# A change to a kernel

A Trainium2 kernel in Tile. Each change is traced through the code before it is run; then its result is given, and at the end why.

## The inputs

From the reference program:

~~~python
kernel_name = 'mk_decoder_preln_d1_seqx_r4_af1ab0'
~~~

The reference program's inputs, by name, type and shape:

~~~text
x: float32 [2, 512, 1024]
ctx_4096: float32 [2, 1024, 1024]
L0_attn_w_qkv: float32 [1536, 1024]
L0_attn_b_qkv: float32 [1536]
L0_attn_w_o: float32 [1024, 1024]
L0_attn_b_o: float32 [1024]
L0_xattn_x1_scale: float32 [1]
L0_xattn_x1_zp: float32 [1]
L0_xattn_x2_scale: float32 [1]
L0_xattn_x2_zp: float32 [1]
L0_ffn_W_org: float32 [1024, 1024]
L0_ffn_lora_down: float32 [8, 1024, 64]
L0_ffn_lora_up: float32 [8, 64, 1024]
L0_ffn_lora_keys: float32 [8, 128]
L0_ffn_Wq: float32 [128, 1024]
~~~

## The kernel

This version passes the check below. Parts that the changes do not touch are left out, as marked.

~~~python
import math
from contextlib import ExitStack
import concourse.bass as bass
import concourse.tile as tile
from concourse import mybir
from concourse.masks import make_identity
from concourse._compat import with_exitstack
F32 = mybir.dt.float32
BF16 = mybir.dt.bfloat16
AF = mybir.ActivationFunctionType
ALU = mybir.AluOpType
AX = mybir.AxisListType
P = 128
B, S, D = 2, 512, 1024
NH, NKV, HD = 32, 8, 32
CTX = 1024
E, R = 8, 64
KD = 128
NT = S // P
NK = D // P
NC = NH * HD // P
KV = NKV * HD
EPS = 1e-5
QMIN, QMAX = 0.0, 255.0
ROUND = 1.5 * 2.0**23
MASKED = -1e20
# ... lines 27 to 33 stand in the diff
NS = 3
QUERIES = ((3,), (2,), (1, 0))
# ... lines 36 to 42 stand in the diff
        self.parts = []
    def latest(self, part, engine=None):
        p0, p1, f0, f1 = part
        return max(
            (
                e[4]
                for e in self.parts
                if e[0] < p1 and p0 < e[1] and e[2] < f1 and f0 < e[3] and e[5] != engine
            ),
            default=0.0,
        )
    def last(self):
        return max((e[4] for e in self.parts), default=0.0)
    def add(self, part, us, engine):
        p0, p1, f0, f1 = part
        self.parts = [
            e
            for e in self.parts
            if not (p0 <= e[0] and e[1] <= p1 and f0 <= e[2] and e[3] <= f1 and e[4] <= us)
        ]
        self.parts.append((p0, p1, f0, f1, us, engine))
def _free(ap):
    n = 1
    for _, size in ap.ap[1:]:
        n *= size
    return n
def _part(ap):
    step, rows = ap.ap[0]
    width = 1 + sum((size - 1) * stride for stride, size in ap.ap[1:])
    row, col = divmod(ap.offset, step) if step else (0, ap.offset)
    return row, row + rows, col, col + width
class Clocks:
    SMALL = 0.22
    FIXED = {"BNStats": 0.60, "BNStatsAggregate": 0.24, "StreamShuffle": 0.76, "Reciprocal": 0.25}
    def __init__(self, nc):
        self.nc = nc
        self.seen = 0
        self.at = {"PE": 0.0, "DVE": 0.0, "Activation": 0.0, "Pool": 0.0, "DMA": 0.0}
        self.written = {}
        self.read = {}
        self.before = {}
        self.slots = {}
        self.used = {}
        self.tile_size = None
    def tile(self, group, bufs, name):
        slots = self.slots.setdefault(group, [])
        self.catch_up()
        if len(slots) == bufs:
            old = min(slots, key=lambda n: self.used.get(n, 1 << 60))
            slots.remove(old)
            self.before[name] = old
        slots.append(name)
        self.written[name], self.read[name] = Regions(), Regions()
    def when(self, ap):
        self.catch_up()
        return self.written[ap.name].latest(_part(ap))
    def now(self, engine):
        self.catch_up()
        return self.at[engine]
    def catch_up(self):
        instructions = self.nc.cur_bb.bb.instructions
        while self.seen < len(instructions):
            self.add(instructions[self.seen])
            self.seen += 1
    def add(self, ins):
        kind = type(ins).__name__[4:]
        engine = str(ins.engine).split(".")[-1]
        if not kind or kind in ("RegisterMove", "TileManualSchedule") or not ins.outs:
            return
        dma = kind == "DMACopy"
# ... lines 113 to 171 left out
        self.log(ins, engine, names, start)
    def log(self, *_):
# ... lines 174 to 195 left out
):
# ... lines 197 to 209 left out
    class Pool:
        def __init__(self, of, name, bufs):
            self.of, self.name, self.bufs = of, name, bufs
        def tile(self, shape, dtype, tag=None, bufs=None, name=None):
            more = {} if bufs is None else {"bufs": bufs}
            t = self.of.tile(shape, dtype, tag=tag, name=name, **more)
            clocks.tile((self.name, tag), bufs or self.bufs, t.name)
            return t
    def pool(name, bufs, on=stack, **kw):
        return Pool(on.enter_context(tc.tile_pool(name=name, bufs=bufs, **kw)), name, bufs)
# ... lines 220 to 225 left out
    small = pool("small", 2)
# ... lines 227 to 229 left out
    qtp = pool("qt", QBUFS, attn)
# ... lines 231 to 240 left out
    xt = [xres.tile([P, D], F32, tag=f"x{t}", name=f"x0_{t}") for t in range(NT)]
# ... lines 242 to 266 left out
    for i in range(2):
        m = constant([P, NT, 4, 32], f"terms{i}", BF16)
        nc.gpsimd.memset(m, 0.0)
        terms.append(m)
    def load_tiles(src, name, cols, per, width, where):
        rows = src.shape[0]
        tiles = []
        for j in range(rows // P // per):
# ... lines 275 to 278 left out
            tiles.append(w)
# ... lines 280 to 283 left out
    def ring_a(shape, name, dtype=F32):
        return ring.tile(shape, dtype, tag="a", bufs=4, name=name)
    def ring_b(shape, name, dtype=F32):
        return ring.tile(shape, dtype, tag="b", bufs=8, name=name)
# ... lines 288 to 302 left out
    def moments(src, name):
        st = small.tile([P, 2, 6], F32, tag="bnst", bufs=4, name=f"st_{name}")
        for h in range(2):
            nc.vector.bn_stats(st[:, h, :], src[:, h * 512 : (h + 1) * 512])
        mv = small.tile([P, 2], F32, tag="mv", bufs=4, name=f"mv_{name}")
        nc.vector.bn_aggr(mv, st.rearrange("p a b -> p (a b)"))
        rstd = small.tile([P, 1], F32, tag="rstd", bufs=4, name=f"rstd_{name}")
# ... lines 310 to 314 left out
    def transpose_f32(dst, t, src, name):
        for g in range(NK // 4):
# ... lines 317 to 325 left out
    def finish(key, made=()):
        done[key] = when(made)
    def ready(key):
        return key in done and done[key] <= clocks.now("PE") + 0.1
    lanes = {}
    LEAD = 0.6
    class Hop:
        def __init__(self, engine, fn, needs=tuple, can=None, key=None, made=tuple):
            self.engine, self.fn, self.needs, self.can = engine, fn, needs, can
            self.key, self.made = key, made
        def go(self):
            self.fn()
            if self.key:
                finish(self.key, self.made())
    def lane(name, *hops):
        lanes.setdefault(name, []).extend(hops)
    def take(name):
        hop = lanes[name].pop(0)
        if not lanes[name]:
            del lanes[name]
        hop.go()
    def dispatch(lead=LEAD):
        going = True
        while going:
            going = False
            pe = clocks.now("PE")
            for name in sorted(lanes):
                hop = lanes[name][0]
                mine = clocks.at[hop.engine]
                if mine > pe + lead or (hop.can and not hop.can()):
                    continue
                if when(hop.needs()) > max(mine, pe) + 0.1:
                    continue
                take(name)
                going = True
                break
    def force(key):
        while key not in done:
            name = next(n for n in sorted(lanes) if any(h.key == key for h in lanes[n]))
            hop = lanes[name][0]
            if hop.can and not hop.can():
                name = next(n for n in sorted(lanes) if not lanes[n][0].can or lanes[n][0].can())
            take(name)
    queue = []
    credit = [0.0]
    at = [0.0]
    last_resort = [iter(())]
    weighted = [0]
    attended = [0]
    def step():
        i = next((i for i, (key, _) in enumerate(queue) if may_start(key)), 0)
        queue.insert(0, queue.pop(i))
        key, gen = queue[0]
        begun.add(key)
        try:
            us = next(gen)
            if us is None:
                return False
            credit[0] -= us
            dispatch()
        except StopIteration:
            queue.pop(0)
            finish(key)
        return True
    begun = set()
    q_live = [0]
    def may_start(key):
        if key == "post":
            return attended[0] >= NC - 1
        if key in begun:
            return True
        if key[0] == "values" and not ready(("vT", 0, 1) if key[1] == 0 else ("vT", 1, 0)):
            return False
        return all(k in done for k in after(key)) and q_live[0] + new_tiles(key) <= QBUFS
    def after(key):
# ... lines 401 to 407 stand in the diff
    def new_tiles(key):
        if key[0] == "first":
            return 6
        return 0 if key[0] != "second" or key[1] == "k" else 1 if key[1] == "v" else 2
    def any_may():
        return any(may_start(key) for key, _ in queue)
    def fill(us):
        credit[0] += us
        while credit[0] > 0 and any_may():
            if not step():
                credit[0] = min(credit[0], 3.0)
                break
    def hold(us):
        while clocks.now("PE") + 0.45 < us:
            if not (any_may() and step()) and next(last_resort[0], None) is None:
                break
    def need(key):
        while key not in done:
            if any(hop.key == key for hops in lanes.values() for hop in hops):
                force(key)
            else:
                step()
    def minus_(out_, a_, b_):
        nc.vector.tensor_tensor(out_, a_, b_, ALU.subtract)
    free = [False]
    xn_free = [2]
    a1_free = [2]
    def take_xn():
        assert xn_free[0] > 0
        xn_free[0] -= 1
    def give_xn():
        xn_free[0] += 1
    swap = [i ^ 1 for i in range(32)]
    xT, kTs, vs, qTs, wo = {}, {}, {}, {}, []
    def rotate(dst, src, bias_col, key):
        name = "_".join(map(str, key))
        bias = bqk_sb[:, bias_col : bias_col + 1]
        bias_swapped = bsw_sb[:, bias_col : bias_col + 1]
        sh = []
        def first():
            sh.append(rope.tile([P, S], F32, tag="sh", name=f"sh_{name}"))
            nc.vector.stream_shuffle(sh[0], src, swap)
        def second():
            nc.vector.scalar_tensor_tensor(sh[0], sh[0], bias_swapped, sin_sb, ALU.add, ALU.mult)
        def third():
            nc.vector.scalar_tensor_tensor(dst, src, bias, cos_sb, ALU.add, ALU.mult)
        def fourth():
            nc.vector.tensor_tensor(dst, dst, sh[0], ALU.add)
        lane(
            (0, "rope"),
            Hop("DVE", first, lambda: [src]),
            Hop("DVE", second),
            Hop("DVE", third),
            Hop("DVE", fourth, key=key, made=lambda: [dst]),
        )
    LOW, HIGH = slice(0, NK // 2), slice(NK // 2, NK)
    WHOLE = slice(0, S)
    COLUMNS = ("k", 0, 1, "v", 2, 3)
    left, right = {}, {}
    vT = {}
    def new_q(name):
        assert q_live[0] < QBUFS
        q_live[0] += 1
        return qtp.tile([P, S], F32, tag="qT", name=name)
    def place(col, b, half):
        if col == "k":
            if b not in kTs:
                kTs[b] = kvp.tile([P, 2, S], F32, tag="kT", name=f"kT{b}")
            return kTs[b][:, half, :]
        if col == "v":
            if b not in vs:
                vs[b] = kvp.tile([P, NT, KV], F32, tag="v", name=f"v{b}")
# ... lines 480 to 494 left out
    def add(col, dst, ps, other, key, bias=None, in_mm=True):
# ... lines 496 to 502 left out
        if in_mm:
            unread.append(key)
        lane((0, "rope"), Hop("DVE", piece, lambda: [ps, other], key=key, made=lambda: [dst]))
    def quarter(ps, weight, xs_, part=WHOLE):
        n = NK // 2
# ... lines 508 to 516 left out
    def g_kept(c, part=WHOLE, bank=None):
        ps = mm([P, S], f"pj_{c}_1") if bank is None else bank
        yield from quarter(ps, left[c][:, LOW, :], xT[0][0], part)
        src, dst = ps[:, part], place(c, 1, 0)[:, part]
        key = ("kept", c, part.start)
        if bank is None:
            unread.append(key)
# ... lines 524 to 527 left out
    def g_first(c, part=WHOLE, bank=None):
        ps = mm([P, S], f"pj_{c}_2") if bank is None else bank
        yield from quarter(ps, left[c][:, HIGH, :], xT[0][1], part)
        last = part.stop == S
        key = ("vT", 0, 0) if c == "v" and last else ("C11", c, part.start)
        dst = place(c, 0, 0)
        add(c, dst[:, part], ps[:, part], place(c, 1, 0)[:, part], key, 0, bank is None)
        if last:
            complete(c, 0, 0, dst)
    def g_second(c):
# ... lines 538 to 541 left out
        yield from quarter(ps, t2[c], x_sums[0])
        finish(("P6", c))
        add(c, both, ps, both, ("U2", c))
        if c == COLUMNS[-1]:
# ... lines 546 to 549 left out
        yield from quarter(ps, left[c][:, LOW, :], xT[1][0])
# ... lines 551 to 553 left out
        yield from quarter(ps, right[c][:, HIGH, :], xT[0][1])
# ... lines 555 to 557 left out
    def g_third(cols):
        for c in cols:
# ... lines 560 to 562 left out
            yield from quarter(ps, right[c][:, LOW, :], xT[0][0])
# ... lines 564 to 567 left out
            yield from quarter(ps, left[c][:, HIGH, :], xT[1][1])
# ... lines 569 to 572 left out
        for c in cols:
            if isinstance(c, int):
                for _ in range(2):
# ... lines 576 to 578 left out
                    wo.append(wo_k)
    def g_values(b, halves_):
        banks = []
        for half in halves_:
            force(("vT", b, half) if not (b and half) else ("U7", "v"))
            src = place("v", b, half)
            ps = mm([P, NT, P], f"tv{b}_{half}")
            for t in range(NT):
                nc.tensor.transpose(ps[:, t, :], src[:, t * P : (t + 1) * P], ident)
                yield 0.11
            banks.append(ps)
# ... lines 590 to 594 left out
    def weight_sums(c):
        i = COLUMNS.index(c)
        low, high = left[c][:, LOW, :], left[c][:, HIGH, :]
        other_low, other_high = right[c][:, LOW, :], right[c][:, HIGH, :]
        def second():
            if not t2s:
                take_xn()
                t2s.append(xnp.tile([P, 2, NK // 2, P], F32, tag="xn", name="t2"))
# ... lines 603 to 606 left out
        may = lambda: xn_free[0] > 0 if i == 0 else i == 1 or ("P6", COLUMNS[i - 2]) in done
        lane(
            (3, "T"),
            Hop("Pool", lambda: of_pool(low, other_low, low), lambda: [low, other_low], key=("T", c, 1)),
            Hop("Pool", second, lambda: [other_high], may, ("T", c, 2), lambda: [t2[c]]),
# ... lines 612 to 617 left out
    def sums_of_x():
        n = NK // 2
        oT[0] = act.tile([P, NC, S], F32, tag="act", name="oT0")
        x_sums.append(oT[0][:, NC - n :, :])
# ... lines 622 to 663 left out
    def of_column(weight):
        of = weight.rearrange("(c p) n -> p c n", p=P)
        def load(dst, n, part=slice(0, NK)):
# ... lines 667 to 669 left out
    for i, col in enumerate("kv"):
        left[col] = ring_a([P, NK, P], f"w{col}0")
        right[col] = ring_a([P, NK, P], f"w{col}1")
    for c in range(4):
        left[c] = ring_b([P, NK, P], f"wq{c}")
        right[c] = ring_b([P, NK, P], f"wq{c + 4}")
# ... lines 676 to 690 left out
    x1_raw = act.tile([P, NT, D], F32, tag="act", name="x1_raw")
    for t in range(NT):
        load_x(x1_raw[:, t, :], NT + t)
# ... lines 694 to 703 left out
    keys_sb = constant([P, E], "keys_sb")
# ... lines 705 to 712 left out
    def halves(tile_):
        return [tile_[:, : NK // 2, :], tile_[:, NK // 2 :, :]]
    xT[0] = halves(act.tile([P, NK, S], F32, tag="act", name="xT0"))
    xn0 = []
    def norm_x0(t):
        xn0.append(xnp.tile([P, D], F32, tag="xn", name=f"xn_a{t}"))
# ... lines 719 to 729 left out
    def first_kv(part):
        for half, gen in ((0, g_kept), (1, g_first)):
# ... lines 732 to 741 left out
    x1_moments = [moments(x1_raw[:, t, :], f"a{NT + t}") for t in range(2)]
# ... lines 743 to 747 left out
    x1_moments += [moments(x1_raw[:, t, :], f"a{NT + t}") for t in range(2, NT)]
    bo_sb = load_bo("bo0")
    def among(a, b, n_a, n_b):
        gens = [(a, n_a), (b, n_b)]
        while gens:
# ... lines 753 to 758 left out
            else:
                gens.append((gen, n))
    xT[1] = [act.tile([P, NK // 2, S], F32, tag="half", name=f"xT1_{h}") for h in range(2)]
    def g_x1(ts):
        for t in ts:
            yield from transpose_f32(xT[1], t, x1_raw[:, t, :], f"a{NT + t}")
# ... lines 765 to 768 left out
    run(among(g_first(0), g_x1(range(NT // 2)), 1, 4))
# ... lines 770 to 774 left out
    def bias_lane(b, x_tiles, load):
        got = []
        def begin():
            take_xn()
            got.append(load())
        def add(t):
            add_bo(x_tiles[t], got[0])
            if t == NT - 1:
                give_xn()
        lane((4, "bias"), Hop("Activation", begin, can=lambda: xn_free[0] > 0))
        for t in range(NT):
            lane(
                (4, "bias"),
                Hop("DVE", lambda t=t: add(t), lambda t=t: [got[0], x_tiles[t]], key=("bias", b, t)),
            )
    inv_s = constant([P, 2], "inv_s")
    nc.vector.reciprocal(inv_s[:, 0:1], qp_sb[:, 0:1])
    nc.vector.reciprocal(inv_s[:, 1:2], qp_sb[:, 2:3])
    z_off = constant([P, 2], "z_off")
    for w in range(2):
        nc.vector.tensor_scalar(
            z_off[:, w : w + 1], qp_sb[:, 2 * w + 1 : 2 * w + 2], -1.0, HALF, ALU.mult, ALU.add
        )
    s12 = constant([P, 1], "s12")
    nc.vector.tensor_tensor(s12, qp_sb[:, 0:1], qp_sb[:, 2:3], ALU.mult)
    zs = constant([P, 2], "zs")
    nc.vector.tensor_scalar(zs, z_off, s12, None, ALU.mult)
    zz = constant([P, 1], "zz")
    nc.vector.tensor_scalar(zz, z_off[:, 0:1], zs[:, 1:2], float(CTX), ALU.mult, ALU.mult)
    scale = 1.0 / math.sqrt(HD)
    stats, mT, pts, oT = {}, {}, {}, {}
    last_sc = [None]
    def sc_free():
        clocks.catch_up()
        return clocks.read[last_sc[0].name].last() if last_sc[0] is not None else 0.0
    def row(s):
        return slice(32 * s, 32 * s + 32)
    def scores(g, j):
        b, c = divmod(g, NC)
        if g not in stats:
            stats[g] = small.tile([P, NT, 4, 2], F32, tag="stats", name=f"stats{g}")
        sc = ps_sc.tile([P, 4, S], F32, tag="sc", name=f"sc{g}_{j}")
        parts = []
        at_col = 0
        for t in QUERIES[j]:
            klen = (t + 1) * P
            part = slice(at_col, at_col + klen)
            at_col += klen
            parts.append((t, klen, part))
            for s in range(4):
                nc.tensor.matmul(
                    sc[:, s, part],
                    qTs[b, c][row(s), t * P : (t + 1) * P],
                    kTs[b][row(s), c // 4, :klen],
                    start=True,
                    stop=True,
                )
        last_sc[0] = sc
        for s in range(4):
            for t, klen, part in parts:
                ms = msp.tile([P, S], F32, tag="ms", name=f"ms{g}_{t}_{s}")
                least = stats[g][:, t, s, 0:1]
                nc.vector.tensor_tensor_reduce(
                    out=ms[:, :klen],
                    in0=sc[:, s, part],
                    in1=mask[:, S - klen :],
                    scale=-scale,
                    scalar=BIG,
                    op0=ALU.add,
                    op1=ALU.min,
                    accum_out=least,
                )
                nc.scalar.activation(
                    ms[:, :klen],
                    ms[:, :klen],
                    AF.Exp,
                    bias=least,
                    scale=-1.0,
                    accum_out=stats[g][:, t, s, 1:2],
                )
# ... lines 855 to 862 stand in the diff
        nc.vector.tensor_tensor(ratio, ratio, total, ALU.mult)
        nc.vector.tensor_scalar(ratio, ratio, 1.0, None, ALU.subtract)
        nc.gpsimd.tensor_tensor(least, least, ratio, ALU.subtract)
        nc.gpsimd.tensor_scalar(least, least, 1.0 / scale, None, ALU.mult)
        term = terms[g % 2]
        nc.gpsimd.tensor_copy(term[:, :, :, 0], least)
        nc.gpsimd.tensor_tensor(least, least, term[:, :, :, 0], ALU.subtract)
        nc.gpsimd.tensor_copy(term[:, :, :, 1], least)
        nc.gpsimd.tensor_tensor(term[:, :, :, 2], least, term[:, :, :, 1], ALU.subtract)
    def turn_terms(g):
        ps = mm([P, NT, P], f"tm{g}", BF16)
        for t in range(NT):
            nc.tensor.transpose(
                ps[:, t, :], terms[g % 2][:, t, :, :].rearrange("p a b -> p (a b)"), identb
            )
        mT[g] = rows.tile([P, S], BF16, tag="mT", name=f"mT{g}")
        nc.scalar.copy(mT[g], ps.rearrange("p a b -> p (a b)"))
    def weights(g, j):
        b, c = divmod(g, NC)
        sc = ps_sc.tile([P, 4, S], F32, tag="sc", name=f"st{g}_{j}")
        parts = []
        n = 0
        for kb in KEYS[j]:
            parts.append((kb, slice(n, n + S - kb * P)))
            n += S - kb * P
        for kb, part in parts:
            for s in range(4):
                nc.tensor.matmul(
                    sc[:, s, part],
                    kTs[b][row(s), c // 4, kb * P : (kb + 1) * P],
                    qTs[b, c][row(s), kb * P :],
                    start=True,
                    stop=False,
                )
            for s in range(4):
                nc.tensor.matmul(
                    sc[:, s, part],
                    onesb[32 * s : 32 * s + 3, :],
                    mT[g][32 * s : 32 * s + 3, kb * P :],
                    start=False,
                    stop=True,
                )
        last_sc[0] = sc
        pt = ptp.tile([P, 4, n], F32, tag=f"pt{j}", name=f"pt{g}_{j}")
        nc.scalar.activation(pt, sc[:, :, :n], AF.Exp, scale=scale)
        for kb, part in parts:
            diagonal = pt[:, :, part.start : part.start + P]
            nc.gpsimd.affine_select(
                out=diagonal,
                in_=diagonal,
                compare_op=ALU.is_ge,
                fill=0.0,
                base=0,
                pattern=[[0, 4], [1, P]],
                channel_multiplier=-1,
            )
        pts[g, j] = pt, parts
        weighted[0] += j == NS - 1
        q_live[0] -= j == NS - 1
    def attend(g):
        b, c = divmod(g, NC)
        pv = ps_pv.tile([P, S], F32, tag="pv", name=f"pv{g}")
        for j in range(NS):
            pt, parts = pts.pop((g, j))
            for kb, part in parts:
                for s in range(4):
                    h = 4 * (c // 4) + s
                    nc.tensor.matmul(
                        pv[row(s), kb * P :],
                        vs[b][:, kb, h * HD : (h + 1) * HD],
                        pt[:, s, part],
                        start=(kb == 0),
                        stop=(kb == NT - 1),
# ... lines 936 to 942 left out
    def load_ctx(b, bufs, dst, release):
        width = bufs[0].shape[-1]
        parts = [(k, c) for k in range(CTX // P) for c in range(0, D, width)]
        n = len(parts)
        def load(i):
            if i < n:
                k, c = parts[i]
                nc.sync.dma_start(bufs[i % len(bufs)], cx[b][k * P : (k + 1) * P, c : c + width])
        def scaled(i):
            r = bufs[i % len(bufs)]
            nc.scalar.activation(r, r, AF.Identity, bias=qp_sb[:, 3:4], scale=inv_s[:, 1:2])
        def bounded(i):
            r = bufs[i % len(bufs)]
            nc.vector.tensor_scalar(r, r, QMIN, QMAX, ALU.max, ALU.min)
        def rounded(i):
            k, c = parts[i]
            nc.vector.tensor_scalar(
                q2_of(b, k)[:, c : c + width],
                bufs[i % len(bufs)],
# ... lines 962 to 966 left out
        def positive(i):
            r = bufs[i % len(bufs)]
            nc.scalar.activation(r, r, AF.Relu, bias=qp_sb[:, 3:4], scale=inv_s[:, 1:2])
        def limited(i):
            r = bufs[i % len(bufs)]
            nc.vector.tensor_scalar(r, r, QMAX, ROUND, ALU.min, ALU.add)
        def rounded_by_act(i):
            k, c = parts[i]
            nc.scalar.activation(
                q2_of(b, k)[:, c : c + width], bufs[i % len(bufs)], AF.Identity, bias=minus
            )
        made = lambda i: [q2_of(b, parts[i][0])]
        raw = lambda i: [bufs[i % len(bufs)]]
        for i in range(len(bufs)):
            load(i)
        for i in range(n):
            name = (3, "ctx", i % len(bufs))
            last = {"key": ("q2", b, i), "made": lambda i=i: made(i)}
            can = lambda i=i: dst(parts[i][0])
            follow = lambda i=i: (load(i + len(bufs)), release() if i + len(bufs) >= n else None)
# ... lines 987 to 1031 left out
    def quantize_rows(b, t):
# ... lines 1033 to 1037 left out
        def multipliers(for_act):
            mean, rstd = got["m"]
            nc.vector.tensor_scalar(rstd, rstd, inv_s[:, 0:1], None, ALU.mult)
            off = got["off"] = small.tile([P, 1], F32, tag="off", bufs=4, name=f"off_{name}")
# ... lines 1042 to 1049 left out
        def new_a():
            a1_free[0] -= 1
            a1[b, t] = small.tile([P, D], BF16, tag="a1", name=f"a1_{name}")
            got["t"] = small.tile([P, 1], F32, tag="total", bufs=NT, name=f"total_{name}")
# ... lines 1054 to 1069 left out
        def rounded_by_act():
            new_a()
            nc.scalar.activation(a1[b, t], got["x"], AF.Identity, bias=minus, accum_out=got["t"])
            give_xn()
        def corrected():
            total = got["t"]
            nc.vector.tensor_scalar(total, total, zs[:, 1:2], zz, ALU.mult, ALU.add)
            nc.vector.scalar_tensor_tensor(xi, xi, total, corr[b], ALU.add, ALU.add)
        of = lambda *keys: lambda: [got[k] if k != "m" else got["m"][1] for k in keys]
        can_x = lambda: xn_free[0] > 0
        can_a = lambda: a1_free[0] > 0
        key = {"key": ("a1", b, t), "made": lambda: [a1[b, t]]}
        hops = [Hop("DVE", begin, lambda: [xi], lambda: ("bias", b, t) in done)]
        if free[0]:
            hops += [
                Hop("DVE", lambda: multipliers(True), of("m")),
                Hop("Activation", scaled_by_act, of("off"), can_x),
                Hop("DVE", limited, of("x")),
                Hop("Activation", rounded_by_act, of("x"), can_a, **key),
            ]
        else:
            hops += [
                Hop("DVE", lambda: multipliers(False), of("m")),
                Hop("DVE", scaled, of("off"), can_x),
                Hop("DVE", bounded),
                Hop("DVE", rounded, tuple, can_a, **key),
                Hop("Activation", totalled, lambda: [a1[b, t]]),
            ]
        hops.append(
            Hop("DVE", corrected, lambda: [got["t"], corr[b]], lambda: ("cs", b) in done, ("fixed", b, t))
        )
        lane((2, "rows", b, t), *hops)
    def g_turn_a(b, t):
        force(("a1", b, t))
        if b not in q1T:
            q1T[b] = act.tile([P, NK, S], BF16, tag="half", name=f"q1T{b}")
        ps = mm([P, NK, P], f"ta{b}_{t}", BF16)
        for k in range(NK):
            nc.tensor.transpose(ps[:, k, :], a1[b, t][:, k * P : (k + 1) * P], identb)
            yield 0.06
        evacuate(q1T[b][:, :, t * P : (t + 1) * P], ps)
        a1_free[0] += 1
    x3 = {}
    def norm_rows(b, t):
        got = {}
        def begin():
            got["m"] = moments(xs[b][t], f"c{b}_{t}")
        def end():
            take_xn()
            x3[b, t] = xnp.tile([P, D], F32, tag="xn", name=f"xn_c{b}_{t}")
            normal(x3[b, t], xs[b][t], *got["m"])
        lane(
            (1, "norm", b, t),
            Hop("DVE", begin, lambda: [xs[b][t]], lambda: ("fixed", b, t) in done),
            Hop(
                "DVE",
                end,
                lambda: [got["m"][1]],
                lambda: xn_free[0] > 0,
                ("x3", b, t),
                lambda: [x3[b, t]],
            ),
        )
    xsum = []
    def g_turn_x(b, t):
        force(("x3", b, t))
        if b not in x3T:
            x3T[b] = act.tile([P, NK, S], F32, tag="act", name=f"x3T{b}")
        yield from transpose_f32(halves(x3T[b]), t, x3.pop((b, t)), f"c{b}_{t}")
        give_xn()
# ... lines 1140 to 1146 stand in the diff
    kscale = 1.0 / (S * math.sqrt(KD))
    def g_route(wqf):
        psq = mm([P, B], "psq")
# ... lines 1150 to 1156 stand in the diff
            nc.vector.tensor_scalar(qrep, onesb, qcol[:, b : b + 1], None, ALU.mult)
            coefs[b] = qrep
    def g_route2():
        for b in range(B):
# ... lines 1161 to 1174 stand in the diff
                nc.vector.tensor_scalar(
                    coef[half, :], pairs[half, :, e], rden[half, :], None, ALU.mult
                )
            coefs[b] = coef
    tail = {}
    tiles = range(NT)
    units = []
    w = {}
    def unit(key, deps, fn):
        units.append((key, deps, fn))
    def load(key, deps, fn, chunks):
        def run():
            w[key[0]] = fn()
            made[key] = lambda: [w[key[0]](k) for k in range(chunks)]
            return iter(())
        unit(key, deps, run)
    made = {}
    def all_of(name, b):
        return [(name, b, t, h) for t in tiles for h in range(2)]
    def W(b, t, h):
        yield from g_tokens(b, t, h, [(oT[b][:, k, :], wo[k]) for k in range(NC)], "wo", "")
        if h:
            quantize_rows(b, t)
    def C(b, t):
        for h in range(2):
            yield from g_tokens(
                b, t, h, [(q1T[b][:, k, :], q2_of(b, k)) for k in range(NK)], "ct", "ctx"
            )
        norm_rows(b, t)
    sums = {}
    def right_sums(quarter, shape, n, name):
        made = {}
        def of(t, k):
            return made[t][k // 2][:, k % 2, :]
        def two(t):
            made[t] = [tail["t"](shape, f"{name}{t}_{i}") for i in range((n + 1) // 2)]
        def first(k):
            if k == 0:
                two(1)
            minus_(of(1, k), quarter(0, 1, k), quarter(0, 0, k))
        def second(k):
            if k == 0:
                two(2)
            minus_(of(2, k), quarter(1, 1, k), of(1, k))
        def third(k):
            minus_(quarter(0, 1, k), quarter(1, 1, k), quarter(0, 1, k))
        def fourth(k):
            if k == 0:
                two(4)
            minus_(of(4, k), quarter(1, 0, k), of(2, k))
        makers = [[lambda k=k, f=f: f(k) for k in range(n)] for f in (first, second, third, fourth)]
        return makers, lambda t: lambda k: of(t, k)
    PAUSE = 0.0
    def by_quarters(product, a_, b_, s_, t_, more, add, hooks=(), late_third=False, ps2=None):
        hooks = dict(hooks)
        def then(n):
            for fn in hooks.get(n, ()):
                fn()
        banks = range(len(more))
        def add_all(i, j, srcs, first=False):
            for h in banks:
                add(i, j, h, srcs[h], first)
        def gather(ps):
            for h in banks:
                nc.vector.tensor_tensor(more[h], more[h], ps[h], ALU.add)
        if ps2:
            add_all(0, 0, ps2, True)
            then(0)
        else:
            then(0)
            ps = yield from product(2, a_(0, 1), b_(1, 0))
# ... lines 1246 to 1248 left out
        ps = yield from product(1, a_(0, 0), b_(0, 0))
# ... lines 1250 to 1254 left out
        ps = yield from product(5, s_[0], t_(1))
# ... lines 1256 to 1260 left out
        ps = yield from product(6, s_[1], t_(2))
# ... lines 1262 to 1267 left out
        def third():
            ps = yield from product(3, s_[0], b_(1, 1))
# ... lines 1270 to 1272 left out
        def seventh():
            ps = yield from product(7, s_[-1], b_(0, 1))
# ... lines 1275 to 1279 left out
        for p in (seventh, third) if late_third else (third, seventh):
            yield from p()
        ps = yield from product(4, a_(1, 1), t_(4))
# ... lines 1283 to 1289 left out
    def rows_product(name, b):
        def product(p, l, r):
            n = NK // 2
# ... lines 1293 to 1301 left out
    def rows_by_quarters(name, b, lhs, weight, t_, hooks, ps2=None):
        n = NK // 2
# ... lines 1304 to 1313 left out
        yield from by_quarters(product, a_, b_, s_, t_, [more[:, i, :] for i in range(2)], add, hooks, ps2=ps2)
    sums = {}
    def store(b, t, cols):
        i = b * NT + t
        nc.sync.dma_start(out[i * P : (i + 1) * P, cols], xs[b][t][:, cols])
    def hidden_by_quarters():
        n = NK // 2
# ... lines 1321 to 1332 left out
        def add(i, j, h, src, first):
# ... lines 1334 to 1336 left out
            coef = coefs[i][:, 2 * j + h : 2 * j + h + 1]
            if first:
                nc.scalar.activation(dst, src, AF.Copy, scale=coef)
            else:
                nc.vector.scalar_tensor_tensor(dst, src, coef, dst, ALU.mult, ALU.add)
# ... lines 1342 to 1348 left out
        yield from by_quarters(product, a_, b_, s_, t_, [more[:, i, :] for i in range(2)], add)
    def up_by_quarters():
        n = NE // 2
# ... lines 1352 to 1382 left out
        yield from by_quarters(
            product, a_, b_, s_, t_, more, add, {0: [sums_right], 2: [sums_left]}, True
        )
    def chain_units(b, w_keys):
        unit(("cs", b), [("q2", b, i) for i in range(CTX // P)], lambda: g_columns(b))
        made["cs", b] = lambda: [corr[b]]
        for t in tiles:
            part = slice(t * P, (t + 1) * P)
            unit(("A", b, t), [("a1", b, t)], lambda t=t: g_turn_a(b, t))
            made["A", b, t] = lambda p=part: [q1T[b][:, k, p] for k in range(NK)]
            unit(("C", b, t), [("A", b, t), ("cs", b)], lambda t=t: C(b, t))
            unit(("X", b, t), [("x3", b, t)] + w_keys, lambda t=t: g_turn_x(b, t))
            made["X", b, t] = lambda p=part: [x3T[b][:, k, p] for k in range(NK)]
    def W_first(b, t):
        ps = [mm([P, 512], f"wo{b}_{t}_{h}") for h in range(2)]
        for k in range(NC):
            while attended[0] <= k or k >= len(wo):
                yield None
            for h in range(2):
                nc.tensor.matmul(
                    ps[h],
                    oT[b][:, k, t * P : (t + 1) * P],
                    wo[k][:, h * 512 : (h + 1) * 512],
                    start=(k == 0),
                    stop=(k == NC - 1),
                )
                yield 0.86
        for h in range(2):
            xh = xs[b][t][:, h * 512 : (h + 1) * 512]
            nc.vector.tensor_tensor(xh, xh, ps[h], ALU.add)
        quantize_rows(b, t)
    def w_units(b):
        unit(("W", b, 0, 0), [], lambda: W_first(b, 0))
        unit(("W", b, 0, 1), [("W", b, 0, 0)], lambda: iter(()))
        for t in tiles[1:]:
            for h in range(2):
                unit(("W", b, t, h), [], lambda t=t, h=h: W(b, t, h))
    def g_post():
        while units:
            for i, (key, deps, fn) in enumerate(units):
                if all(ready(d) for d in deps):
                    break
            else:
                if not free[0]:
                    yield None
                    continue
                i = soonest()
                key, deps, fn = units[i]
                for d in deps:
                    force(d)
            units.pop(i)
            yield from run_unit(key, fn)
    def soonest():
        while True:
            could = [
                (max(done[d] for d in deps), i)
                for i, (_, deps, _) in enumerate(units)
                if all(d in done for d in deps)
            ]
            if could:
                return min(could)[1]
            before = sum(len(hops) for hops in lanes.values())
            dispatch(1e3)
            if sum(len(hops) for hops in lanes.values()) == before:
                take(sorted(lanes)[0])
    SMALL = ("A", "C", "X", "cs", "S", "R1", "R2", "qf", "down")
    def run_unit(key, fn):
        for us in fn():
            if us != PAUSE:
                yield us
                continue
            small_ones = True
            while small_ones:
                small_ones = False
                for i, (other, deps, other_fn) in enumerate(units):
                    if other[0] in SMALL and all(ready(d) for d in deps):
                        units.pop(i)
                        yield from run_unit(other, other_fn)
                        small_ones = True
                        break
# ... lines 1463 to 1479 stand in the diff
    q2_tiles = {}
    def q2_of(b, k):
        if (b, k // 2) not in q2_tiles:
            q2_tiles[b, k // 2] = (ring_a if b == 0 else tail["q2"])(
                [P, 2, D], f"q2_{b}_{k // 2}", BF16
            )
        return q2_tiles[b, k // 2][:, k % 2, :]
    def place_of(b):
        if b:
            return lambda k: True
        return lambda k: ("third", k // 4) in done
    fill(3.0)
    credit[0] = 0.0
    last = B * NC
    second_product = []
    def second():
        second_product.extend(
            (
                yield from rows_product("wo", 1)(
                    2, oT[1][:, : NK // 2, :256], lambda k: wo[k][:, :512]
                )
            )
        )
    beside = second()
    slots = sum(SLOT_S) + sum(SLOT_T)
    rate = FILL_1 / (NC * slots + SLOT_S[0] + SLOT_T[0] + SLOT_S[1] + SLOT_T[1])
    for g in range(last + 1):
        for j in range(NS):
            at[0] = g + j / NS
            if g == last:
                last_resort[0] = beside
            if g == NC + 1 and j == 2:
                rate = FILL_2 / ((NC - 1) * slots + SLOT_S[2] + SLOT_T[2])
            if g < last:
                if j == 0:
                    need(("q", g))
                    if g == NC // 2:
                        need(("k", 0, 1))
                    if g == NC:
                        need(("k", 1, 0))
                    if g == NC + NC // 2:
                        need(("k", 1, 1))
                scores(g, j)
            if j == 1 and g > 1:
                if g - 2 == NC // 2:
                    for key in [("second", c) for c in COLUMNS] + [("values", 0)]:
                        need(key)
                if g - 2 == NC:
                    for key in [("third", i) for i in range(3)] + [("values", 1)]:
                        need(key)
                hold(when([pts[g - 2, n][0] for n in range(NS)]))
                attend(g - 2)
            fill(rate * SLOT_S[j])
            now_kb = (g - 2, NS - 1) if j == 0 else (g - 1, j - 1)
            if now_kb[0] >= 0:
                hold(max(sc_free(), when([mT[now_kb[0]]])))
                weights(*now_kb)
            dispatch()
            if j == 0 and g:
                hold(when([terms[(g - 1) % 2]]))
                turn_terms(g - 1)
            fill(rate * SLOT_T[j])
            hold(sc_free())
        if g < last:
            split(g)
        if g == 2:
            bias_lane(0, xt, lambda: bo_sb)
            def begin_ctx0():
                take_xn()
# ... lines 1549 to 1552 left out
        if g == NC - 1:
# ... lines 1554 to 1556 left out
            queue.append(("post", g_post()))
# ... lines 1558 to 1569 left out
    def in_tail(tag, bufs):
        return lambda shape, name, dtype=F32: tailp.tile(shape, dtype, tag=tag, bufs=bufs, name=name)
# ... lines 1572 to 1577 left out
    for t in range(NT):
        xi = tail_x([P, D], f"x1_{t}")
        load_x(xi, NT + t)
        xs[1].append(xi)
    half = NK // 2
# ... lines 1583 to 1608 left out
    load(("qf",), [("C", 0, t) for t in tiles], lambda: load_rows(wqfT, "wqf", ring_a), NK)
    load(("down",), [("R1",)], lambda: load_rows(down, "down", ring_a), NK)
# ... lines 1611 to 1616 left out
    def org_rows(i):
        for k in range(i * NK // 2, (i + 1) * NK // 2):
            wk_ = ring_b([P, D], f"worg{k}")
            nc.sync.dma_start(wk_, worgT[k * P : (k + 1) * P, :])
            org.append(wk_)
    org = []
    org_sums = []
    def output_by_quarters():
# ... lines 1625 to 1633 left out
        yield from rows_by_quarters("wo", 1, oT[1], lambda k: wo[k], wo_t, hooks, second_product)
    def base_unit(b):
        hooks = {}
        if b == 0:
            of = quarters_of(lambda k: org[k])
            makers, t_ = right_sums(of, [P, 2, 512], NK // 2, "tb")
            org_sums.append(t_)
            sums_lane(makers, "tb", lambda k: [org[k], org[NK // 2 + k]])
# ... lines 1642 to 1647 left out
        yield from rows_by_quarters("wb", b, x3T[b], lambda k: org[k], org_sums[0], hooks)
    def up_unit():
        yield from up_by_quarters()
    def hidden_unit():
        w["up"] = load_rows(up, "up", ring_b)
        yield from hidden_by_quarters()
    def g_sums():
        for b in range(B):
            for h in range(2):
                key = {"key": ("xsum",), "made": lambda: [xsum[0]]} if b and h else {}
                lane(
                    (5, "xsum"),
# ... lines 1660 to 1662 left out
    unit(("S",), [("X", b, t) for b in range(B) for t in tiles], g_sums)
    unit(("R1",), [("xsum",), ("qf",)], lambda: g_route(w["qf"]))
    made["R1",] = lambda: [coefs[b] for b in range(B)]
    unit(("R2",), [("R1",)], g_route2)
    made["R2",] = lambda: [coefs[b] for b in range(B)]
    unit(("W", 1), [("C", 0, t) for t in tiles] + all_of("W", 0), output_by_quarters)
    unit(("B", 0), [("W", 1)] + [("X", 0, t) for t in tiles], lambda: base_unit(0))
    unit(("B", 1), [("B", 0)] + [("X", 1, t) for t in tiles], lambda: base_unit(1))
    unit(("H",), [("B", 1), ("R2",), ("down",)], hidden_unit)
    unit(("U",), [("H",)], up_unit)
    queue.append(("post", g_post()))
    while queue:
        step()
_OUTS = [((B * S, D), "float32")]
def _layout(i):
# ... lines 1678 to 1689 left out
    given = {
        "x": np.asarray(i["x"]).reshape(B * S, D),
# ... lines 1692 to 1702 left out
        "down": np.asarray(i["L0_ffn_lora_down"]).transpose(1, 0, 2).reshape(D, E * R),
        "up": np.asarray(i["L0_ffn_lora_up"]).reshape(E * R, D),
# ... lines 1705 to 1710 left out
def kernel(**inputs):
# ... lines 1712 to 1714 left out
    from concourse import mybir as _mybir
    from concourse.bass_utils import run_bass_kernel_spmd as _run
# ... lines 1717 to 1719 left out
    for name, a in arrays.items():
        args.append(nc.dram_tensor(name, a.shape, _mybir.dt.from_np(a.dtype), kind="ExternalInput").ap())
    for i, (shape, dtype) in enumerate(_OUTS):
        dt = _mybir.dt.from_np(_np.dtype(dtype))
        args.append(nc.dram_tensor(f"out_{i}_dram", shape, dt, kind="ExternalOutput").ap())
# ... lines 1725 to 1727 left out
    return r.results[0]["out_0_dram"].reshape(B, S, D)
~~~

## The check

Each version is built for the chip and then run in the instruction-level simulator with its race detector on. The run must end, and the outputs must be finite and agree with the reference within bounds. A version can fail by a data race, a semaphore race, a deadlock, NaN or inf, wrong values, a read of memory that it has not written, or a refusal by the build. The simulator fills memory that was never written with NaN and refuses most reads of bytes that still belong to an earlier tile. Tile gives a tile its slot at its first write; tiles of one tag take their slots in the order in which the code first writes them, while other ready work may be reordered; a deadlock over slots is found when the kernel is built. The race detector takes semaphore waits and drains, with what follows from them, as order. Queue order serves between TensorE's matmuls and transposes, except in the row-tile case below; on another engine it does not order a compute instruction's write after an earlier compute instruction's read, whatever the distance. It also counts as data races, when nothing orders them, two engines on one PSUM bank and 32-partition quadrant, reads included; two matmuls from different row tiles of one tiling mode into one bank and quadrant; and two Pool instructions in which different Q7 cores both read or both write the same 16 partitions, the cores being counted from each operand's start partition. A wait on an engine's compute instruction covers its earlier compute instructions. Most reads of SBUF or PSUM bytes last written under another tensor's name are refused, padding included.

## Change 1, to the kernel above

~~~diff
--- before.py
+++ after.py
@@ -27,7 +27,7 @@
 BIG = 3.0e38
 HALF = 128.0
 EXP_AND_LOG = 6
-QBUFS = 11
+QBUFS = 12
 IN_ORDER = {
     getattr(mybir.EngineType, n) for n in ('PE', 'DVE', 'Activation', 'Pool')
 }
@@ -36,7 +36,7 @@
 KEYS = ((0,), (1,), (2, 3))
 SLOT_S = (2.7, 0.0, 2.9)
 SLOT_T = (1.4, 2.2, 1.8)
-FILL_1 = 113
+FILL_1 = 110
 FILL_2 = 80.0
 class Regions:
     def __init__(self):
@@ -401,7 +401,7 @@
         if key[0] == "second":
             return [("first", 2)]
         if key[0] == "third":
-            return [("second", c) for c in (("k", 0), (1, "v"), (2, 3))[key[1]]]
+            return [("second", c) for c in COLUMNS]
         if key[0] == "values":
             return [("third", 1) if key[1] else ("second", "v")]
         return []
@@ -855,8 +855,8 @@
     def split(g):
         st = stats.pop(g)
         least, total = st[:, :, :, 0], st[:, :, :, 1]
-        log = small.tile([P, NT, 4], F32, tag="log", name=f"log{g}")
-        ratio = small.tile([P, NT, 4], F32, tag="ratio", name=f"ratio{g}")
+        log = small.tile([P, NT, 4], F32, tag="log", bufs=1, name=f"log{g}")
+        ratio = small.tile([P, NT, 4], F32, tag="ratio", bufs=1, name=f"ratio{g}")
         nc.scalar.activation(log, total, AF.Ln)
         nc.scalar.activation(ratio, log, AF.Exp, scale=-1.0)
         nc.gpsimd.tensor_tensor(least, least, log, ALU.subtract)
@@ -1140,7 +1140,7 @@
     def sum_tokens(b, h):
         part = slice(h * NK // 2, (h + 1) * NK // 2)
         if not xsum:
-            xsum.append(small.tile([P, B, NK], F32, tag="xsum", name="xsum"))
+            xsum.append(small.tile([P, B, NK], F32, tag="xsum", bufs=1, name="xsum"))
         nc.vector.tensor_reduce(xsum[0][:, b, part], x3T[b][:, part, :], AX.X, ALU.add)
     coefs = {}
     NE = E * R // P
@@ -1150,7 +1150,7 @@
         for k in range(NK):
             nc.tensor.matmul(psq, wqf(k), xsum[0][:, :, k], start=(k == 0), stop=(k == NK - 1))
             yield 0.25
-        qcol = small.tile([P, B], F32, tag="qcol", name="qcol")
+        qcol = small.tile([P, B], F32, tag="qcol", bufs=1, name="qcol")
         nc.vector.tensor_copy(qcol, psq)
         for b in range(B):
             qrep = small.tile([P, P], F32, tag="a1", name=f"qrep{b}")
@@ -1161,14 +1161,14 @@
             pss = mm([P, E], f"pss{b}")
             nc.tensor.matmul(pss, coefs[b], keys_sb, start=True, stop=True)
             yield 0.3
-            rmax = small.tile([P, 1], F32, tag="rmax", name=f"rmax{b}")
+            rmax = small.tile([P, 1], F32, tag="rmax", bufs=1, name=f"rmax{b}")
             nc.vector.tensor_reduce(rmax, pss, AX.X, ALU.max)
             nc.vector.tensor_scalar(rmax, rmax, -kscale, None, ALU.mult)
-            ex = small.tile([P, E], F32, tag="ex", name=f"ex{b}")
-            rden = small.tile([P, 1], F32, tag="rden", name=f"rden{b}")
+            ex = small.tile([P, E], F32, tag="ex", bufs=1, name=f"ex{b}")
+            rden = small.tile([P, 1], F32, tag="rden", bufs=1, name=f"rden{b}")
             nc.scalar.activation(ex, pss, AF.Exp, bias=rmax, scale=kscale, accum_out=rden)
             nc.vector.reciprocal(rden, rden)
-            coef = small.tile([P, NE], F32, tag="coef", name=f"coef{b}")
+            coef = small.tile([P, NE], F32, tag="coef", bufs=1, name=f"coef{b}")
             pairs = ex.rearrange("p (j e) -> p j e", e=2)
             for e in range(2):
                 half = slice(e * R, (e + 1) * R)
@@ -1463,17 +1463,18 @@
         finish(key, made[key]() if key in made else ())
     def other_q():
         yield from among(g_kept(1), g_x1(range(NT // 2, NT)), 1, 4)
+        yield from g_first(1)
         yield from g_kept(2)
         yield from g_kept(3)
         sums_of_x()
-        for c in (1, 2, 3):
-            yield from g_first(c)
+        yield from g_first(2)
+        yield from g_first(3)
         for c in COLUMNS[1:]:
             weight_sums(c)
     queue.append((("first", 2), other_q()))
     for c in COLUMNS:
         queue.append((("second", c), g_second(c)))
-        if c == 2:
+        if c == "v":
             queue.append((("values", 0), g_values(0, [1])))
     queue += [(("third", 0), g_third(("k", 0))), (("third", 1), g_third((1, "v")))]
     queue += [(("third", 2), g_third((2, 3))), (("values", 1), g_values(1, [0, 1]))]
~~~

### Trace

1. Diff in order.
   - `QBUFS` 11→12: pool `qt`, tag `qT`, slots `[P, S]` F32 of 2048 B per partition; also the limit in `may_start` and `new_q`.
   - `FILL_1` 113→110: the filler rate until `g == NC + 1`, `j == 2`.
   - `after("third")`: each third waits for all six seconds.
   - `log`, `ratio` in `split`: tags of pool `small` go from its default 2 slots to 1.
   - `xsum`: 2 slots to 1.
   - `qcol`: 2 to 1.
   - `rmax`, `ex`, `rden`, `coef` in `g_route2`: 2 to 1.
   - `other_q`: `g_first(1)` moves in front of `g_kept(2)`; `values 0` is queued after `v` instead of after column 2.

2. Space. Growth is 2048 B. Raw savings are log 64, ratio 64, xsum 2·8·4 = 64, qcol 8, rmax 4, ex 32, rden 4 and coef 4·4 = 16 B, 256 B in all, somewhat more with padding. The net is under 2 KiB. The other pools' lines are left out, so no total can be formed. The savings were plainly hunted for byte by byte, so space is tight, but nothing printed decides it.

3. `QBUFS` against `new_q`'s `assert q_live[0] < QBUFS`. `first` counts 6 tiles, and column 0 has presumably made 2, giving 8. The seconds by `new_tiles` are k 0, then 0, 1, 2, 3 at 2 each and v at 1, so 9; the total is 17. At g = 6, j = 1 `need` demands all seconds. `weights(g, 2)` decrements `q_live`, and it is called at j = 0 with `now_kb = (g - 2, 2)`, so by then g = 0..4 have finished: 5 decrements. 17 − 5 = 12, which the limit 12 admits. The lines that would give back the `v` tile are left out, and a return could only lower the count. `assert` does not fire on this count.

4. Can the wider `after("third")` stall the Python generator loop? Seconds do not wait on thirds: `("second")` returns `("first", 2)`. At g = 8 `need(("q", 8))` steps the queue; seconds were all forced at g = 6, so thirds are startable then. `step` falls back to index 0 where nothing may start. No circle in the keys.

5. `other_q`. `g_first(1)` reads `place(1, 1, 0)`, which `g_kept(1)` wrote in the line before, and `left[1]`, `xT[0]`, which exist already. The first writer comes before the reader under the same names. `sums_of_x` still precedes `weight_sums`. In `g_first(1)` nothing visible reads `x_sums`. For `values 0`, `may_start` requires `ready(("vT", 0, 1))` and `after` requires `("second", "v")`; the earlier position is still gated by both. `FILL_1` alters only how much work is emitted per slot.

6. `log` and `ratio` with one slot. In `split(0)` ACT writes `log0`, ACT reads it for `ratio0`, Pool subtracts it from `least`. `ratio0` is then read by DVE and Pool inside the same call. `split(1)` writes `log1` a whole g later. All readers of `log0` and `ratio0` shown precede that write in code and need nothing from g = 1, so the slot is released. The same for g = 7 and g = 15.

7. `xsum` is made once under `if not xsum`, `qcol` once in `g_route`. One tile, one slot: nothing to wait for.

8. `g_route2`, b = 0 then b = 1. `rmax0` is last read by the Exp of b = 0 (`bias=rmax`). `ex0` and `rden0` are last read by the `tensor_scalar` into `coef0`. Those need nothing of b = 1, so `rmax1`, `ex1`, `rden1` get the slots once those instructions end.

9. `coef` is different: `coefs[b] = coef` keeps the tile past the loop. Who reads `coef0` after that? `hidden_by_quarters`, in its `add`: `coef = coefs[i][:, 2 * j + h : 2 * j + h + 1]`, with `i` the quarter row, 0 and 1. Unit `("H",)` depends on `("R2",)`, so all these reads are written in the code after `g_route2` has emitted both batches. With 2 slots, both tiles were live together. With `bufs=1`, the first write of `coef1` needs the slot of `coef0`, and that is released only after all accessors of `coef0`, hence after every `add(0, j, h)` in hidden.

10. Could the scheduler let those adds pass the blocked `coef1` write? On an engine whose order is not fixed, other ready work may be reordered; there the question is whether the adds with i = 0 can all finish without any add with i = 1. The products run 2, 1, 5, 6, 3, 7, 4, each giving two PSUM banks (h = 0, 1). `add_all(0, 0, ...)` serves the first. For quarter row 0 to be complete, the (0, 1) result needs product 3 (`s_[0]`, `b_(1, 1)`), which comes fifth. In the schedule of seven products, product 5 belongs to both (0, 1) and (1, 1). If its bank is scaled into row 1 directly, that read takes `coefs[1]`, which waits for `coef1`; the bank stays held while products 6 and 3 need more banks.

11. The lines after products 5 and 6, and the number of `mm` banks, are left out. If the row-1 read holds product 5's banks and product 3 needs those banks, a circle is: `coef1`'s write → release of `coef0` → the (0, 1) adds of product 3 → PSUM slots in order → row-1 reads → `coef1`. If row 1 is touched only after product 3 and DVE's order is not fixed, the order could be legal, by deferring a `g_route2` write past half of the hidden unit.

12. Could it be stale data instead of a stall? `coef0` stays owned until its last accessor, and Tile waits for release; so no overwrite under a live reader follows. The fault, if met, is a slot deadlock at build.

13. Remaining: in `Clocks.tile`, a full `slots` of length 1 removes the older name and records `before`; `written` of the old name is kept, so `when([coefs[0], coefs[1]])` via `made["R2",]` still finds an entry.

14. Weighing: the reordering and the counts close. The one firm fault shape is two `coef` tiles both live in one slot, with the earlier one's readers in code after the later one's first write. An escape through reordering exists only if the unseen adds permit it. Space is a smaller risk. The forecast is a deadlock over the `coef` slot at build.

Verdict before the run: it deadlocks (chance of passing: 20 in 100).

### Result

The version deadlocked.

~~~text
DeadlockException: Deadlock detected!
Tile coef1_4452 (needed by I-4453, InstTensorScalarPtr from kernel.py::1175) is waiting for a slot of tag 'coef' of pool 'small' (bufs=1); all of that tag's slots are held by coef0_4440.
If the tiles on a line above must be live at the same time, raise bufs= for their tag or give some of them another tag.
  line 1726, in kernel: with _tile.TileContext(nc) as tc:
~~~

## Trying a fix

Step 9 found this fault. The message names `coef1_4452`, first written by the `tensor_scalar` in `g_route2`, waiting for the single slot of tag `coef` that `coef0_4440` holds. `coefs[b] = coef` keeps both tiles for the hidden unit, so this tag alone needs its two slots back.

~~~diff
--- before.py
+++ after.py
@@ -1169,5 +1169,5 @@
             nc.scalar.activation(ex, pss, AF.Exp, bias=rmax, scale=kscale, accum_out=rden)
             nc.vector.reciprocal(rden, rden)
-            coef = small.tile([P, NE], F32, tag="coef", bufs=1, name=f"coef{b}")
+            coef = small.tile([P, NE], F32, tag="coef", name=f"coef{b}")
             pairs = ex.rearrange("p (j e) -> p j e", e=2)
             for e in range(2):
~~~

With the default two slots of pool `small`, `coef1` no longer waits for the readers of `coef0` in the hidden unit. The other tags cut to one slot have their last readers before the next first write. The slot costs 16 B per partition before padding; the failing build got past allocation to a slot wait, but a space total tight to the last bytes could still refuse it. A fault hidden behind the deadlock is the other risk. Chance of passing: 83 in 100.

The patched version passed the check.

The run confirms that `coef` needs its second slot and that no other fault stopped this version; the patched version was not run on a chip. The patch cures the fault. It gives up only the `coef` part of the slot savings, 16 B per partition before padding, and keeps `QBUFS` at 12 and `bufs=1` on the other tags. The run does not show how much space is left.

## Why change 1 failed

The rule comes from the message's own advice: tiles of one tag that must be live at the same time need as many slots as there are of them. Here `coefs[b] = coef` makes that two, one per batch. Before the change, the default of `pool("small", 2)` gave each batch its own slot.

How `coef0` is kept from being released first, likely by readers that stand behind work needing `coef1`, rests on lines left out.

On a chip. The build stops while the instructions are being ordered, so no program exists and nothing reaches a chip.

The trace in hindsight. Step 9 decided it. Steps 10 and 11, on how the circle closes, rested on left-out lines of `by_quarters` and an unprinted count of PSUM banks; the result shows that no escape by reordering was found, but not the exact circle.

Step 3 assumed column 0's 2 tiles and left the return of `v` open; the pass at `QBUFS = 12` and `FILL_1 = 110` shows that the assert holds there. The patched version keeps one slot for `log`, `ratio`, `xsum`, `qcol`, `rmax`, `ex` and `rden`, which bears out steps 6 to 8, and it fits in space with `coef` at two slots, which settles the space question of step 2 for that version.

To carry over. When a change cuts a tag to `bufs=1`, check whether a loop stores its tiles in a dict or list, as `coefs[b] = coef` does, and whether any reader of the first stands in code after the first write of the second. Such a reader is a warning and not yet a deadlock: the wait closes into a circle only where that reader cannot run before the second tile's first write.
